# A change to a kernel

A Trainium2 kernel in raw Bass for eight cores. Each change is traced through the code before it is run; then its result is given, and at the end why.

## The inputs

From the reference program:

~~~python
kernel_name = 'mk_seq_preln_d1_jaxref_1024_4da2b6'
~~~

The reference program's inputs, by name, type and shape, before any split over the cores:

~~~text
L0_attn_hidden_states: float32 [8, 2048, 1024]
L0_attn_Wq: float32 [1024, 1024]
L0_attn_bq: float32 [1024]
L0_attn_Wk: float32 [1024, 1024]
L0_attn_bk: float32 [1024]
L0_attn_Wv: float32 [1024, 1024]
L0_attn_bv: float32 [1024]
L0_attn_Wo: float32 [1024, 1024]
L0_attn_bo: float32 [1024]
L0_ffn_wqkv: float32 [2, 1024, 1536]
L0_ffn_q_scale: float32 [2, 64]
L0_ffn_k_scale: float32 [2, 64]
L0_ffn_wo: float32 [2, 512, 1024]
L0_ffn_ln_g: float32 [2, 1024]
L0_ffn_ln_b: float32 [2, 1024]
L0_ffn_w1: float32 [2, 1024, 5460]
L0_ffn_b1: float32 [2, 5460]
L0_ffn_w2: float32 [2, 2730, 1024]
L0_ffn_b2: float32 [2, 1024]
~~~

## The kernel

This version passes the check below. Parts that the changes do not touch are left out, as marked.

~~~python
import contextlib
import numpy as np
import ml_dtypes
import concourse.bass as bass
import concourse.mybir as mybir
from concourse.bass_utils import run_bass_kernel_spmd
F32 = mybir.dt.float32
BF16 = mybir.dt.bfloat16
AF = mybir.ActivationFunctionType
ALU = mybir.AluOpType
AX = mybir.AxisListType
BF = ml_dtypes.bfloat16
N = 2048
DM = 1024
NT = 16
# ... lines 16 to 42 left out
def _inner_xpos_tables():
# ... lines 44 to 50 left out
    scale = base[None, :] ** power[:, None]
    scale = np.concatenate([scale, scale], -1)
    return (np.cos(freqs) * scale, np.sin(freqs) * scale,
            np.cos(freqs) / scale, np.sin(freqs) / scale)
# ... lines 55 to 65 left out
def host_constants():
# ... lines 67 to 76 left out
    c["mats"] = np.concatenate([np.eye(128), _two_heads(R_O.T), _two_heads(_rot_half_mat().T),
                                _two_heads(np.ones((64, 64))), np.full((128, 128), 1.0 / DM)],
# ... lines 79 to 131 left out
class Sem:
    def __init__(self, handle, table, known):
        self.handle, self.table, self.known, self.count = handle, table, known, 0
    def up(self, *key, by=1):
        self.count += by
        self.table[key] = self.count
        return self.handle, by
    def at(self, *key):
        return self.handle, self.table[key] if self.known else 1
# ... lines 141 to 150 left out
LAST_UNIT = (2, 7, 12, 17)
def build_program(values, known):
    nc = bass.Bass("TRN2", target_bir_lowering=False)
    x_d = nc.dram_tensor("x", [N, DM], F32, kind="ExternalInput").ap()
    out_d = nc.dram_tensor("out", [N, DM], F32, kind="ExternalOutput").ap()
    x1s_d = nc.dram_tensor("x1s", [N, DM], F32, kind="Internal").ap()
    consts = host_constants()
    dconst = {nm: nc.dram_tensor("c_" + nm, list(a.shape),
                                 BF16 if a.dtype == BF else F32,
                                 kind="ExternalInput").ap()
              for nm, a in consts.items()}
    wshapes = {
        "wq_t": (8, 128, 1024), "wk_t": (8, 128, 1024), "wv_r": (8, 128, 1024),
        "wo_r": (8, 128, 1024), "par": (128, 160), "bv_rep": (128, 1024), "bo_rep": (128, 1024),
        "wqkv_qk": (2, 8, 128, 1024), "wv_i": (2, 8, 128, 512),
        "wo_i": (2, 4, 128, 1024), "w1a_t": (2, NU - 1, 128, 1024),
        "w1g_t": (2, NU - 1, 128, 1024), "w1l_t": (2, 1, 128, 1024),
        "w2_t": (2, 8, 128, NU * 128),
        "qks_rep": (128, 256),
    }
    dw = {nm: nc.dram_tensor(nm, list(sh), F32, kind="ExternalInput").ap()
          for nm, sh in wshapes.items()}
    stack = contextlib.ExitStack()
    def SB(name, shape, dt, where=stack):
        return where.enter_context(nc.sbuf_tensor(name, shape, dt)).ap()
    def PSUM(name, shape, dt):
        return stack.enter_context(nc.psum_tensor(name, shape, dt)).ap()
    def sem(name):
        return Sem(stack.enter_context(nc.semaphore(name)), values.setdefault(name, {}), known)
    def ring(name, n):
        return [sem(f"{name}{i}") for i in range(n)]
    with stack:
        SC = [PSUM("SC0", [128, 1024], F32), PSUM("SC1", [128, 1024], F32)]
        CX = PSUM("CX", [128, 1024], F32)
        FL = PSUM("FL", [128, 1024], F32)
        BANK = [t[:, h * 512:(h + 1) * 512] for t in (SC[0], SC[1], CX, FL) for h in range(2)]
        mats = SB("mats", [128, 640], BF16); matsf = SB("matsf", [128, 256], F32)
        idb, R_OT, R_IT, hsum, mean = [mats[:, i * 128:(i + 1) * 128] for i in range(5)]
        idf, swap = matsf[:, 0:128], matsf[:, 128:256]
        par = SB("params", [128, 160], F32)
        bq_sb, bk_sb = par[:, 0:8], par[:, 8:16]
        layers = lambda a, n: par[:, a:a + 2 * n].rearrange("p (l n) -> p l n", l=2)
# ... lines 193 to 198 stand in the diff
        lnv = SB("lnv", [128, 2], F32); rstd = SB("rstd", [128, 2], F32)
        qmax = SB("qmax", [128, 8], F32); qk2 = SB("qk2", [128, 2], F32)
# ... lines 201 to 207 stand in the diff
        hT = SB("hT", [128, DC, N], BF16, outer)
        SB("pad1", [128, 32], BF16, outer)
        cosO = SB("cosO", [128, N], BF16, outer); sinO = SB("sinO", [128, N], BF16, outer)
        qraw = [SB(f"qraw{i}", [128, 512], BF16, outer) for i in range(2)]
        sq = [SB(f"sq{i}", [128, 512], BF16, outer) for i in range(2)]
        t1 = [SB(f"t1_{i}", [128, 512], F32, outer) for i in range(2)]
        fourth = contextlib.ExitStack()
        xt3 = SB("xt3", [128, 1024], F32, fourth)
        fourth.close()
        t2 = [SB(f"t2_{i}", [128, 512], F32, outer) for i in range(2)]
        b_rep = SB("b_rep", [128, 1024], F32, outer)
# ... lines 219 to 225 stand in the diff
        lden = SB("lden", [128, 512], F32, outer); rden = SB("rden", [128, 512], F32, outer)
        h0 = SB("h0", [128, 1024], F32, outer)
        h1 = [h0.bitcast(BF16)[:, i * 1024:(i + 1) * 1024] for i in range(2)]
        SB("pad2", [128, 1024], BF16, outer)
        qks = SB("qks", [128, 256], F32, outer); qka = SB("qka", [128, 256], F32, outer)
        tiles = contextlib.ExitStack()
        xt = [SB(f"xt{i}", [128, 1024], F32, tiles) for i in range(3)]
        tiles.close()
        wqk = [SB(f"wqk{i + 1}", [128, 2, 1024], BF16, outer) for i in range(3)]
        outer.close()
        inner = contextlib.ExitStack()
        xfT = SB("xfT", [128, DC, 2052], F32, inner)
        xb = SB("xb", [128, DC, 2052], BF16, inner)
        tab = contextlib.ExitStack()
        cq8 = SB("cq8", [128, N], BF16, tab); sq8 = SB("sq8", [128, N], BF16, tab)
        ckb = SB("ckb", [128, N], BF16, tab); skb = SB("skb", [128, N], BF16, tab)
        tab.close()
        w1 = [SB(f"w1_{i}", [128, 1024], BF16, inner) for i in range(5)]
        x2 = [SB(f"x2_{i}", [128, 512], BF16, inner) for i in (6, 7)]
        xc = [SB(f"xc{i}", [128, 512], F32, inner) for i in range(2)]
        att = contextlib.ExitStack()
        CAi = SB("CAi", [128, 512], F32, att); CBi = SB("CBi", [128, 512], F32, att)
        rdi = SB("rdi", [128, 512], F32, att)
        qri = [SB(f"qri{i}", [128, 512], BF16, att) for i in range(2)]
        wvi_st = contextlib.ExitStack()
        wvi = SB("wvi", [128, DC, 512], BF16, wvi_st)
        wvi_st.close()
        Ei = [SB(f"Ei{i}", [128, 2, 512], BF16, att) for i in range(4)]
        att.close()
        fin = contextlib.ExitStack()
        xr = [SB(f"xr{i}", [128, 1024], F32, fin) for i in range(4)]
        fin.close()
        hn = SB("hn", [128, DC, 1024], BF16, inner)
        vst = contextlib.ExitStack()
        vi = SB("vi", [128, NT, 4, 3, 64], BF16, vst)
        cxi = SB("cxi", [128, 4, N], BF16, vst)
        qi1 = SB("qi1", [128, N], BF16, vst); ki1 = SB("ki1", [128, N], BF16, vst)
        wqi = [SB(f"wqi{i}", [128, 1024], BF16, vst) for i in range(3)]
        wst = contextlib.ExitStack()
        qi0 = SB("qi0", [128, N], BF16, wst); ki0 = SB("ki0", [128, N], BF16, wst)
        wst.close()
        woi = SB("woi", [128, 4, 1024], BF16, vst)
# ... lines 268 to 283 left out
        XS = [ctxT.bitcast(F32)[:, i, :] for i in range(8)]
# ... lines 285 to 287 left out
        cst = sem("const_loaded"); idl = sem("idb_loaded"); ini = sem("memset_done"); vones = sem("va_ones")
# ... lines 289 to 291 left out
        wv_ld = ring("wv_loaded", 8); v_mm = sem("v_mm"); v_ev = sem("v_evicted")
        bvr = sem("bv_loaded")
        def sp_x_tile(e, t):
            if t >= 8:
                e.wait_ge(*h_rdy.at(t - 8))
            e.dma_start(XS[t % 8], x_d[t * 128:(t + 1) * 128, :]).then_inc(*x_ld[t % 8].up(t, by=16))
        def sp_ln1(e):
            sp_x_tile(e, 0)
            e.dma_start(mats, dconst["mats"]).then_inc(*idl.up("idb", by=16))
            for t in (1, 2, 3, 4):
                sp_x_tile(e, t)
            e.dma_start(b_rep, dw["bv_rep"]).then_inc(*bvr.up("bv", by=16))
            sp_x_tile(e, 5)
            e.dma_start(par, dw["par"]).then_inc(*cst.up("par", by=16))
            sp_x_tile(e, 6)
            e.dma_start(cosO, dconst["cosO"]).then_inc(*cst.up("cos", by=16))
            e.dma_start(sinO, dconst["sinO"]).then_inc(*cst.up("sin", by=16))
            sp_x_tile(e, 7)
            e.dma_start(matsf, dconst["matsf"]).then_inc(*cst.up("matsf", by=16))
            e.dma_start(qks, dw["qks_rep"]).then_inc(*cst.up("all", by=16))
            for t in range(8, NT):
# ... lines 313 to 318 left out
                           src[:, i * 512:(i + 1) * 512]).then_inc(*bst.up(ph, t, i))
            e.wait_ge(*bst.at(ph, t, 1))
            e.bn_aggr(bnm[:, t % 2, :], bns[:, t % 2, :]).then_inc(*bst.up(ph, t))
        def act_row_rstd(e, ph, t):
            e.wait_ge(*bst.at(ph, t))
            e.activation(lnv[:, t % 2:t % 2 + 1], bnm[:, t % 2, 1:2], AF.Ln,
                         bias=eps5).then_inc(*rlv.up(ph, t))
            e.wait_ge(*rlv.at(ph, t))
            e.activation(rstd[:, t % 2:t % 2 + 1], lnv[:, t % 2:t % 2 + 1], AF.Exp,
                         scale=-0.5).then_inc(*rrs.up(ph, t))
        def dve_ln1(e):
            e.memset(eps5, 1e-5).then_inc(*ini.up("eps5"))
            e.memset(eps18, 1e-18).then_inc(*ini.up("eps18"))
            e.memset(ln125, float(np.log(0.125))).then_inc(*ini.up("ln125"))
            for t in range(NT + 7):
                if t < NT:
                    e.wait_ge(*x_ld[t % 8].at(t))
                    dve_row_stats(e, 0, t, XS[t % 8])
                if 1 <= t <= NT:
                    dve_ln1_apply(e, t - 1)
                s, r = divmod(t - 7, 4)
                if t >= 10 and r == 3:
                    for j in (2 * s, 2 * s + 1):
                        dve_qk_max(e, 0, j)
                if 6 <= t < NT + 6:
                    if t == 6:
                        e.wait_ge(*bvr.at("bv"))
                    dve_v_evict(e, t - 6)
                if 7 <= t and s < 4:
                    for j in (2 * s, 2 * s + 1):
                        if r == 0:
                            dve_qk_raw(e, 0, j)
                        elif r == 1:
                            dve_qk_sin(e, 0, j)
            dve_bound(e, 0)
        def dve_ln1_apply(e, t):
            e.wait_ge(*rrs.at(0, t))
            if t >= 2:
                e.wait_ge(*h_tp.at(t - 2))
            e.tensor_scalar(h1[t % 2], XS[t % 8], bnm[:, t % 2, 0:1], rstd[:, t % 2:t % 2 + 1],
                            ALU.subtract, ALU.mult).then_inc(*h_rdy.up(t))
        def dve_v_evict(e, t):
# ... lines 361 to 367 stand in the diff
            e.wait_ge(*rlv.at("tables"))
            for t in range(NT + 1):
                if t < NT:
                    act_row_rstd(e, 0, t)
                if t >= 1:
                    e.wait_ge(*h_tp.at(t - 1))
                    e.copy(hT[:, :, (t - 1) * 128:t * 128],
                           TP1[(t - 1) % 2].rearrange("p (c n) -> p c n", c=DC)).then_inc(*hT_ev.up(t - 1))
            act_bound(e, 0)
        TP1 = [BANK[4].bitcast(BF16), BANK[5].bitcast(BF16)]
        def pool_ln1(e):
            for h in range(2):
                for c in range(0, DC, 2):
                    e.dma_start(wvo[:, c:c + 2, h * 512:(h + 1) * 512],
# ... lines 382 to 388 stand in the diff
                if s == 1:
                    for g in (1, 2, 3):
                        pool_wqk(e, g)
                for j in (2 * s, 2 * s + 1):
                    pool_qk_sum(e, 0, j)
            for c in range(DC):
                if c == 0:
                    e.wait_ge(*v_mm.at(NT - 1, 1))
                e.dma_start(wvo[:, c, :], dw["wo_r"][c]).then_inc(*wo_ld.up(c, by=16))
        def pe_v(e, t):
            for h in range(2):
                if t >= 2:
                    e.wait_ge(*v_ev.at(t - 2, h))
                for c in range(DC):
                    if t == 0 and c % 2 == 0:
                        e.wait_ge(*wv_ld[4 * h + c // 2].at("wv"))
                    i = e.matmul(SC[t % 2][:, h * 512:(h + 1) * 512], HT(c, t * 128, 128),
                                 wvo[:, c, h * 512:(h + 1) * 512], start=c == 0, stop=c == 7)
                i.then_inc(*v_mm.up(t, h))
        def pe_ln1(e):
            e.wait_ge(*idl.at("idb"))
            for t in range(NT + 6):
                s, r = divmod(t - 5, 4)
                if t >= 9 and r == 0:
                    for j in (2 * s - 2, 2 * s - 1):
                        pe_qk_norm(e, 0, j)
                if t < NT:
                    e.wait_ge(*h_rdy.at(t))
                    if t >= 2:
                        e.wait_ge(*hT_ev.at(t - 2))
                    for c in range(DC):
                        i = e.transpose(TP1[t % 2][:, c * 128:(c + 1) * 128],
                                        h1[t % 2][:, c * 128:(c + 1) * 128], idb)
                    i.then_inc(*h_tp.up(t))
                if 4 <= t < NT + 4:
                    e.wait_ge(*hT_ev.at(t - 4))
                    pe_v(e, t - 4)
                if t >= 5 and s < 4:
                    for j in (2 * s, 2 * s + 1):
                        if r == 0:
                            pe_qk_proj(e, 0, j, 0, 8)
                        elif r == 2:
# ... lines 431 to 441 left out
        def pool_wqk(e, g):
            for i, nm in ((0, "wq_t"), (1, "wk_t")):
                if g >= 4:
                    e.wait_ge(*qk_mm.at(g - 3, 6 + i))
                e.dma_start(wqk_of(g)[:, i, :], dw[nm][g]).then_inc(*wqk_ld[i][g % 4].up(g, by=16))
        def pe_qk_proj(e, g, j, c0, c1):
            s, i = divmod(j, 2)
            if c0 == 0:
# ... lines 450 to 453 left out
                elif g >= 1:
# ... lines 455 to 463 left out
        def dve_qk_raw(e, g, j):
# ... lines 465 to 469 left out
            e.tensor_scalar(qraw[i], FLB[i], b, None, ALU.add, ALU.bypass).then_inc(*qk_raw.up(g, j, 0))
            if j >= 2:
                e.wait_ge(*qk_out.at(g, j - 2))
            elif g >= 1:
                e.wait_ge(*qk_out.at(g - 1, j + 6))
            e.scalar_tensor_tensor(t1[i], FLB[i], b, cosO[:, s * 512:(s + 1) * 512], ALU.add,
                                   ALU.mult).then_inc(*qk_raw.up(g, j, 1))
# ... lines 477 to 479 left out
        def dve_qk_sin(e, g, j):
            s, i = divmod(j, 2)
            e.wait_ge(*qk_rot.at(g, j))
            e.tensor_tensor(t2[i], FLB[i], sinO[:, s * 512:(s + 1) * 512],
                            ALU.mult).then_inc(*qk_sin.up(g, j))
        def pool_qk_square(e, g, j):
# ... lines 486 to 489 left out
            elif g >= 1:
                e.wait_ge(*qk_nrm.at(g - 1, j + 6))
            e.tensor_tensor(sq[i], qraw[i], qraw[i], ALU.mult).then_inc(*qk_sq.up(g, j))
        def pool_qk_sum(e, g, j):
# ... lines 494 to 497 left out
            e.tensor_tensor((qT, kT)[i][g % 2][:, s * 512:(s + 1) * 512], t1[i], t2[i],
                            ALU.add).then_inc(*qk_out.up(g, j))
# ... lines 500 to 508 left out
            e.tensor_reduce(qmax[:, 4 * i + s:4 * i + s + 1], FLB[i], AX.X,
                            ALU.max).then_inc(*qk_max.up(g, j))
        def dve_bound(e, g):
            e.wait_ge(*qk_max.at(g, 7))
            if g >= 1:
                e.wait_ge(*bd_p.at(g - 1))
            e.tensor_reduce(qk2, qmax.rearrange("p (i s) -> p i s", i=2), AX.X,
                            ALU.max).then_inc(*bd_q.up(g))
            e.wait_ge(*bd_q.at(g))
            if g >= 1:
                e.wait_ge(*bd_n.at(g - 1))
            e.tensor_tensor(pmax[:, 0:1], qk2[:, 0:1], qk2[:, 1:2], ALU.mult).then_inc(*bd_p.up(g))
            e.wait_ge(*bd_sw.at(g))
            e.tensor_tensor(pmax[:, 1:2], pmax[:, 0:1], FL[:, 0:1], ALU.max).then_inc(*bd_m.up(g))
            e.wait_ge(*bd_e.at(g))
            if g >= 2:
                e.wait_ge(*ex.at(g - 2, 63))
            e.tensor_scalar(negB[:, g % 2:g % 2 + 1], pmax[:, 3:4], -1.0, None, ALU.mult,
                            ALU.bypass).then_inc(*bd_n.up(g))
        def pe_bound(e, g):
            e.wait_ge(*bd_p.at(g))
            e.matmul(FL[:, 0:1], swap, pmax[:, 0:1], start=True, stop=True).then_inc(*bd_sw.up(g))
        def act_bound(e, g):
            e.wait_ge(*bd_m.at(g))
            e.activation(pmax[:, 2:3], pmax[:, 1:2], AF.Ln).then_inc(*bd_l.up(g))
            e.wait_ge(*bd_l.at(g))
            e.activation(pmax[:, 3:4], pmax[:, 2:3], AF.Exp, bias=ln125, scale=0.5).then_inc(*bd_e.up(g))
        sc_mm = sem("scores"); ex = sem("exp"); cx_mm = sem("ctx_mm"); cx_ev = sem("ctx_evicted")
        dn_l = sem("den_ln"); dn_r = sem("den_recip"); cx_out = sem("ctx_out")
        def pe_score(e, g, n):
            s, kc = divmod(n, 16)
            if g >= 1 or n >= 2:
                e.wait_ge(*ex.at(*(g, n - 2) if n >= 2 else (g - 1, n + 62)))
            if n == 0:
                e.wait_ge(*qk_out.at(g, 7))
            for h in range(2):
                p = slice(64 * h, 64 * h + 64)
                m = e.matmul(SC[n % 2][:, h * 512:(h + 1) * 512], kT[g % 2][p, kc * 128:(kc + 1) * 128],
                             qT[g % 2][p, s * 512:(s + 1) * 512], start=True, stop=True)
            m.then_inc(*sc_mm.up(g, n))
        def v_ones(v, t, g, h):
            return v[:, t, g, h:h + 2, :].rearrange("p a d -> p (a d)")
# ... lines 551 to 561 stand in the diff
            e.wait_ge(*v_ev.at(NT - 1, 1))
            e.wait_ge(*vones.at("ones"))
            for g in range(DC):
                for n in range(64):
                    pe_score(e, g, n)
                    if g + 1 < DC:
                        j, r = divmod(n, 7)
                        if r == 2 and j >= 1 and j <= 8:
                            pe_qk_rot(e, g + 1, j - 1)
                        if r == 4 and j >= 1 and j <= 8:
                            pe_qk_norm(e, g + 1, j - 1)
                        if j < 8:
                            c0 = r + 1 if r else 0
                            pe_qk_proj(e, g + 1, j, c0, r + 2)
                        if n == 63:
                            pe_bound(e, g + 1)
                    r = n % 16
                    behind = (3, 2) if r == 1 else () if r == 2 else (3,)
                    for d in behind:
                        if n >= d:
                            pe_ctx(e, g, n - d)
                        elif g >= 1:
                            pe_ctx(e, g - 1, n - d + 64)
            for n in (61, 62, 63):
                pe_ctx(e, 7, n)
        def act_exp(e, g, n):
# ... lines 588 to 634 stand in the diff
                    if n % 16 == 2 and (g or n >= 16):
                        dve_ctx_evict(e, *(g, n // 16 - 1) if n >= 16 else (g - 1, 3))
                    if g + 1 < DC:
                        j, r = divmod(n, 7)
                        if r == 0 and j >= 1 and j <= 8:
                            dve_qk_raw(e, g + 1, j - 1)
                        if r == 2 and j >= 1 and j <= 8:
# ... lines 642 to 652 stand in the diff
                for j in range(8):
                    pool_qk_square(e, g, j)
                    pool_qk_sum(e, g, j)
                if g + 3 < DC:
                    pool_wqk(e, g + 3)
        bor = sem("bo_loaded"); xbo = sem("x_plus_bo"); wo_mm = sem("wo_mm"); x1 = sem("x1_sum")
        x1_st = ring("x1_stored", 4); xo_ld = ring("x_again", 4); h0_rdy = sem("h0_ready"); h0_tp = sem("h0_transposed")
        xf_ev = sem("xf_evicted"); xb_rdy = sem("xb_ready"); col0 = sem("col0_zero")
        tab_ld = sem("tables_loaded")
        def sp_tables(e, l):
            for sb, nm in ((cq8, "cq8"), (sq8, "sq8"), (ckb, "ckb"), (skb, "skb")):
                e.dma_start(sb, dconst[nm]).then_inc(*tab_ld.up(l, by=16))
        XT = xt + [xt3]
        def sp_x_again(e, t):
            if t >= 4:
                e.wait_ge(*x1_st[t % 4].at(t - 4))
                e.wait_ge(*h0_rdy.at(t - 4))
            e.dma_start(XT[t % 4], x_d[t * 128:(t + 1) * 128, :]).then_inc(*xo_ld[t % 4].up(t, by=16))
        def sp_oproj(e):
            e.wait_ge(*v_ev.at(NT - 1, 1))
            e.dma_start(b_rep, dw["bo_rep"]).then_inc(*bor.up("bo", by=16))
            e.wait_ge(*qk_mm.at(7, 7))
            for t in range(3):
                sp_x_again(e, t)
            e.wait_ge(*qk_out.at(7, 7))
            e.wait_ge(*qk_nrm.at(7, 7))
            sp_tables(e, 0)
            for t in range(NT):
                if t + 3 < NT:
                    sp_x_again(e, t + 3)
                e.wait_ge(*x1.at(t, 1))
                e.dma_start(x1s_d[t * 128:(t + 1) * 128, :], XT[t % 4]).then_inc(*x1_st[t % 4].up(t, by=16))
        def pool_oproj(e):
            e.wait_ge(*cx_mm.at(7, 3))
# ... lines 687 to 693 stand in the diff
            for t in range(NT + 3):
                if t < NT:
                    e.wait_ge(*xo_ld[t % 4].at(t))
                    e.tensor_tensor(XT[t % 4], XT[t % 4], b_rep, ALU.add).then_inc(*xbo.up(t))
                if t >= 3:
                    e.wait_ge(*xf_ev.at(t - 3, 1))
                    n = 1 + (t - 3) * 128
                    e.tensor_copy(xb[:, :, n:n + 128], xfT[:, :, n:n + 128]).then_inc(*xb_rdy.up(t - 3))
        def pe_oproj(e):
            for t in range(NT + 2):
                if t < NT:
                    for h in range(2):
# ... lines 706 to 712 stand in the diff
                            m = e.matmul(SC[t % 2][:, h * 512:(h + 1) * 512], ctxT[:, c, t * 128:(t + 1) * 128],
                                         wvo[:, c, h * 512:(h + 1) * 512], start=c == 0, stop=c == 7)
                        m.then_inc(*wo_mm.up(t, h))
                if t >= 2:
                    e.wait_ge(*h0_rdy.at(t - 2))
# ... lines 718 to 724 stand in the diff
                    m.then_inc(*h0_tp.up(t - 2))
        def dve_oproj(e):
            for t in range(NT + 1):
                if t < NT:
                    e.wait_ge(*xbo.at(t))
                    for h in range(2):
                        e.wait_ge(*wo_mm.at(t, h))
                        sl = slice(h * 512, (h + 1) * 512)
                        e.tensor_tensor(XT[t % 4][:, sl], SC[t % 2][:, sl], XT[t % 4][:, sl],
                                        ALU.add).then_inc(*x1.up(t, h))
                    e.wait_ge(*x1.at(t, 1))
                    dve_row_stats(e, 1, t, XT[t % 4])
                if t >= 1:
                    e.wait_ge(*rrs.at(1, t - 1))
                    if t >= 2:
                        e.wait_ge(*h0_tp.at(t - 2))
                    e.tensor_scalar(h0, XT[(t - 1) % 4], bnm[:, (t - 1) % 2, 0:1],
                                    rstd[:, (t - 1) % 2:(t - 1) % 2 + 1], ALU.subtract,
                                    ALU.mult).then_inc(*h0_rdy.up(t - 1))
        def act_oproj(e):
            for t in range(NT + 2):
                if t < NT:
                    act_row_rstd(e, 1, t)
                if t >= 2:
                    e.wait_ge(*h0_tp.at(t - 2))
                    for i in range(2):
                        n = 1 + (t - 2) * 128
                        e.copy(xfT[:, 4 * i:4 * i + 4, n:n + 128],
                               (CX, FL)[t % 2][:, i * 512:(i + 1) * 512].rearrange(
                                   "p (c n) -> p c n", c=4)).then_inc(*xf_ev.up(t - 2, i))
        wvi_ld = sem("wvi_loaded"); wqi_ld = ring("wqi_loaded", 3)
        woi_ld = sem("woi_loaded")
        vi_mm = sem("vi_mm"); vi_evA = sem("vi_evicted_a"); vi_evB = sem("vi_evicted_b")
        vi_one = sem("vi_ones")
        qi_mm = sem("qi_mm"); qi_raw = sem("qi_raw"); qi_rot = sem("qi_rot"); qi_sin = sem("qi_sin")
        qi_sq = sem("qi_squared"); qi_nrm = sem("qi_norm"); qi_ln = sem("qi_norm_ln")
        qi_rn = sem("qi_rnorm"); qi_sum = sem("qi_sum"); qi_out = sem("qi_out")
        nbi = sem("inner_bound")
        def dve_inner_bound(e):
            e.wait_ge(*cst.at("all"))
            e.tensor_scalar(qka, qks, -1.0, None, ALU.mult, ALU.bypass).then_inc(*nbi.up("neg"))
            e.wait_ge(*nbi.at("neg"))
# ... lines 767 to 771 left out
            e.scalar_tensor_tensor(negBi, smax[:, 0:4:2], -8.0, smax[:, 1:4:2], ALU.mult,
                                   ALU.mult).then_inc(*nbi.up("all"))
        def pool_wvi(e, l):
            for c in range(DC):
                e.dma_start(wvi[:, c, :], dw["wv_i"][l, c]).then_inc(*wvi_ld.up(l, by=16))
        def pool_wqi(e, l, h):
# ... lines 778 to 781 left out
            e.dma_start(wqi[slot], dw["wqkv_qk"][l, 4 * i + p]).then_inc(*wqi_ld[slot].up(l, h, by=16))
        def pool_woi(e, l):
            e.wait_ge(*si_mm.at(l, 53))
            for p in range(4):
                e.dma_start(woi[:, p, :], dw["wo_i"][l, p]).then_inc(*woi_ld.up(l, by=16))
        def pool_vi_ones(e, l):
            if l == 0:
                e.wait_ge(*wo_mm.at(NT - 1, 1))
# ... lines 790 to 792 left out
        def pe_vi(e, l, t):
            if l == 0:
                if t == 0:
                    e.wait_ge(*x1.at(NT - 1, 1))
                e.wait_ge(*xb_rdy.at(t))
            elif t == 0:
                e.wait_ge(*w2_xb.at(l - 1, 0, 7, 1))
            elif t == 8:
# ... lines 801 to 818 left out
        def pe_qi_proj(e, l, p, j, c0, c1):
            s, i = divmod(j, 2)
            before = prev_pair(l, p, j)
            if c0 == 0:
                if j < 2:
                    e.wait_ge(*wqi_ld[(8 * l + j % 2 + 2 * p) % 3].at(l, 2 * p + i))
                    if p == 0:
                        e.wait_ge(*(w2_add.at(l - 1, 1, 7, 1) if l else xf_ev.at(NT - 1, 1)))
                if j < 2 and p == 0 and l == 0:
                    e.wait_ge(*xb_rdy.at(3))
                elif p == 0 and l == 0:
                    e.wait_ge(*xb_rdy.at(4 * s + 3))
                elif p == 0 and l == 1 and s >= 2:
                    e.wait_ge(*w2_xb.at(l - 1, 1, 7, 1))
                if before:
                    e.wait_ge(*qi_ln.at(*before))
                    e.wait_ge(*qi_sin.at(*before))
# ... lines 836 to 840 left out
        def dve_qi_raw(e, l, p, j):
            s, i = divmod(j, 2)
            before = prev_pair(l, p, j)
            e.wait_ge(*qi_mm.at(l, p, j))
            if before:
                e.wait_ge(*qi_sq.at(*before))
                e.wait_ge(*qi_out.at(*before))
            e.tensor_copy(qri[i], FLB[i]).then_inc(*qi_raw.up(l, p, j, 0))
            e.scalar_tensor_tensor(u1[i], FLB[i], (qs_sb, ks_sb)[i][:, l:l + 1],
                                   (cq8, ckb)[i][:, s * 512:(s + 1) * 512], ALU.mult,
                                   ALU.mult).then_inc(*qi_raw.up(l, p, j))
# ... lines 852 to 854 left out
        def dve_qi_sin(e, l, p, j):
            s, i = divmod(j, 2)
            before = prev_pair(l, p, j)
            e.wait_ge(*qi_rot.at(l, p, j))
            if before:
                e.wait_ge(*qi_sum.at(*before))
            e.scalar_tensor_tensor(u2[i], FLB[i], (qsr_sb, ksr_sb)[i][:, l:l + 1],
                                   (sq8, skb)[i][:, s * 512:(s + 1) * 512], ALU.mult,
                                   ALU.mult).then_inc(*qi_sin.up(l, p, j))
        def pool_qi_square(e, l, p, j):
            before = prev_pair(l, p, j)
            e.wait_ge(*qi_raw.at(l, p, j, 0))
            if before:
                e.wait_ge(*qi_nrm.at(*before))
            e.tensor_tensor(sqi[j % 2], qri[j % 2], qri[j % 2], ALU.mult).then_inc(*qi_sq.up(l, p, j))
# ... lines 870 to 873 left out
        def act_qi_rnorm(e, l, p, j):
            before = prev_pair(l, p, j)
            e.wait_ge(*qi_nrm.at(l, p, j))
            if before:
                e.wait_ge(*qi_out.at(*before))
            e.activation(rn[j % 2], FLB[j % 2], AF.Ln, bias=eps18).then_inc(*qi_ln.up(l, p, j))
            e.wait_ge(*qi_ln.at(l, p, j))
            e.activation(rn[j % 2], rn[j % 2], AF.Exp, scale=-0.5).then_inc(*qi_rn.up(l, p, j))
        def pool_qi_sum(e, l, p, j):
            e.wait_ge(*qi_sin.at(l, p, j))
            e.tensor_tensor(u1[j % 2], u1[j % 2], u2[j % 2], ALU.add).then_inc(*qi_sum.up(l, p, j))
        def dve_qi_out(e, l, p, j):
# ... lines 886 to 890 left out
            e.tensor_tensor((qi, ki)[i][p % 2][:, s * 512:(s + 1) * 512], u1[i], rn[i],
                            ALU.mult).then_inc(*qi_out.up(l, p, j))
# ... lines 893 to 943 left out
        def pe_iscore(e, l, M):
# ... lines 945 to 947 left out
            else:
                e.wait_ge(*vi_evA.at(l, NT - 2))
                e.wait_ge(*vi_evB.at(l, NT - 1))
            if m in FIRST_UNIT:
                e.wait_ge(*qi_out.at(l, p, 2 * s + 1))
            for kc, q0, n, col, w in parts:
                for h in range(2):
                    r = slice(64 * h, 64 * h + 64)
                    q = s * 512 + q0
                    i = e.matmul(SC[M % 2][:, h * 512 + col:h * 512 + col + n],
                                 ki[p % 2][r, kc * 128:(kc + 1) * 128], qi[p % 2][r, q:q + n],
                                 start=True, stop=True)
            i.then_inc(*si_mm.up(l, M))
        def act_iexp(e, l, M):
# ... lines 962 to 965 left out
            src = SC[M % 2].rearrange("p (h n) -> p h n", h=2)
            e.activation(Ei[M % 4][:, :, 0:width], src[:, :, 0:width], AF.Exp,
                         bias=negBi[:, l:l + 1]).then_inc(*ei.up(l, M))
        def pool_mask(e, l, M):
# ... lines 970 to 978 left out
            msk.up(l, M, by=0)
        def pe_ictx(e, l, M):
# ... lines 981 to 986 left out
            for k, (kc, q0, n, col, w) in enumerate(parts):
                for h in range(2):
                    i = e.matmul(CX[:, h * 512 + q0:h * 512 + q0 + n], v_ones(vi, kc, p, h),
# ... lines 990 to 994 left out
        def dve_ictx_evict(e, l, p, s):
            e.wait_ge(*ci_mm.at(l, p, s))
            before = (l, p, s - 1) if s else (l, p - 1, 3) if p else None
            if before:
                e.wait_ge(*ci_out.at(*before, 1))
                e.wait_ge(*di_r.at(*before))
            e.tensor_copy(CAi, CX[:, 0:512]).then_inc(*ci_ev.up(l, p, s, 0))
            e.tensor_copy(CBi, CX[:, 512:1024]).then_inc(*ci_ev.up(l, p, s))
        def act_irecip(e, l, p, s):
            before = (l, p, s - 1) if s else (l, p - 1, 3) if p else None
            e.wait_ge(*ci_ev.at(l, p, s))
            if before:
                e.wait_ge(*ci_out.at(*before, 1))
            e.activation(rdi[0:64, :], CAi[64:128, :], AF.Ln).then_inc(*di_l.up(l, p, s, 0))
            e.activation(rdi[64:128, :], CBi[0:64, :], AF.Ln).then_inc(*di_l.up(l, p, s, 1))
            e.wait_ge(*di_l.at(l, p, s, 1))
            e.activation(rdi, rdi, AF.Exp, scale=-1.0).then_inc(*di_r.up(l, p, s))
        def dve_ictx_scale(e, l, p, s):
            e.wait_ge(*di_r.at(l, p, s))
            e.wait_ge(*ci_ev.at(l, p, s))
            for h, c in ((0, CAi), (1, CBi)):
                r = slice(64 * h, 64 * h + 64)
                e.tensor_tensor(cxi[r, p, s * 512:(s + 1) * 512], c[r, :], rdi[r, :],
                                ALU.mult).then_inc(*ci_out.up(l, p, s, h))
# ... lines 1019 to 1022 left out
        def pe_iwo(e, l, s, c):
# ... lines 1024 to 1030 left out
            elif s == 3 or c >= 4:
# ... lines 1032 to 1036 left out
        def dve_iwo_add(e, l, s, c):
            e.wait_ge(*wi_mm.at(l, s, c))
            x = xfT[:, c, 1 + s * 512:1 + (s + 1) * 512]
            e.tensor_tensor(x, wo_bank(s, c), x, ALU.add).then_inc(*wi_add.up(l, s, c))
        def pool_iwo_cast(e, l, s, c):
            e.wait_ge(*wi_add.at(l, s, c))
            sl = slice(1 + s * 512, 1 + (s + 1) * 512)
# ... lines 1044 to 1126 left out
        def act_square(e, l, s, c):
# ... lines 1128 to 1130 left out
            elif l:
                e.wait_ge(*ln_sm.at(l - 1, 3))
            e.activation(x2[c], XB(c, s * 512, 512), AF.Square).then_inc(*ln_x2.up(l, s, c))
        def pe_ln_sums(e, l, s):
            ps = (CX, FL)[s % 2]
            if s == 0:
                e.wait_ge(*ci_ev.at(l, 3, 3))
            elif s == 1:
# ... lines 1139 to 1148 left out
        def dve_ln_var(e, l, s):
            ps = (CX, FL)[s % 2]
# ... lines 1151 to 1155 left out
            e.scalar_tensor_tensor(rs[s % 2], ps[:, 512:1024], 1e-5, rs[s % 2], ALU.add,
                                   ALU.subtract).then_inc(*ln_vr.up(l, s))
        def act_ln_rstd(e, l, s):
# ... lines 1159 to 1163 left out
            e.activation(rs[s % 2], rs[s % 2], AF.Ln).then_inc(*ln_ln.up(l, s))
            e.wait_ge(*ln_ln.at(l, s))
            e.activation(rs[s % 2], rs[s % 2], AF.Exp, scale=-0.5).then_inc(*ln_rs.up(l, s))
# ... lines 1167 to 1174 left out
        def pool_ln_center(e, l, ms, k):
            s, c = LN_ORDER[ms][k]
            before = ln_before(l, ms, k)
            e.wait_ge(*ln_mu.at(l, s))
            e.wait_ge(*wi_add.at(l, s, c))
            if before:
                e.wait_ge(*hn_rdy.at(*before))
# ... lines 1182 to 1185 left out
        def dve_ln_scale(e, l, ms, k):
# ... lines 1187 to 1189 left out
            e.tensor_tensor(xc[k % 2], xc[k % 2], rs[s % 2], ALU.mult).then_inc(*ln_xm.up(l, s, c))
        def act_ln_out(e, l, ms, k):
# ... lines 1192 to 1195 left out
            e.activation(hn[:, c, (s % 2) * 512:(s % 2 + 1) * 512], xc[k % 2], AF.Identity,
                         bias=lnb_sb[:, l, c:c + 1], scale=lng_sb[:, l, c:c + 1]).then_inc(*hn_rdy.up(l, s, c))
# ... lines 1198 to 1234 left out
        def pool_w1(e, l, ms, k):
# ... lines 1236 to 1240 left out
            elif ms:
                e.wait_ge(*f_a.at(l, 0, NU - 1, 1))
            src = dw["w1l_t"][l, 0] if u == NU - 1 else dw[("w1a_t", "w1g_t")[i]][l, u]
            e.dma_start(w1[slot], src).then_inc(*w1_ld[slot].up(l, ms, k, by=16))
        def pool_w2(e, l, ms, k):
# ... lines 1246 to 1248 left out
            elif ms:
                e.wait_ge(*w2_mm.at(l, 0, 7))
            gq, hb = divmod(k, 2)
            e.dma_start(w2[slot], dw["w2_t"][l, gq][:, hb * 1408:(hb + 1) * 1408]).then_inc(
                *w2_ld[slot].up(l, ms, k, by=16))
        def pe_ffn_in(e, l, ms):
            for u in range(NU):
                for hf in range(2):
                    for i, f in ((0, f_a), (1, f_g))[:1 if u == NU - 1 else 2]:
                        k = 2 * u + i
                        slot = ((2 * l + ms) * W1_TILES + k) % 5
                        ps = SC[i][:, hf * 512:(hf + 1) * 512]
# ... lines 1261 to 1264 left out
                        elif ms == 0:
# ... lines 1266 to 1274 left out
        def act_ffn_in(e, l, ms):
            for u in range(NU):
                for hf in range(2):
# ... lines 1278 to 1280 left out
                    if u < NU - 1:
                        e.wait_ge(*f_g.at(l, ms, u, hf))
                        e.activation(gg[hf], SC[1][:, hf * 512:(hf + 1) * 512], AF.Gelu,
                                     bias=b1g_sb[:, l, u:u + 1]).then_inc(*f_gl.up(l, ms, u, hf))
                    else:
                        e.wait_ge(*f_a.at(l, ms, u, hf))
                        e.activation(gg[hf][0:64, :], SC[0][64:128, hf * 512:(hf + 1) * 512], AF.Gelu,
                                     bias=b1g_sb[64:128, l, u:u + 1]).then_inc(*f_gl.up(l, ms, u, hf))
# ... lines 1289 to 1294 left out
        def dve_ffn_in(e, l, ms):
            for u in range(NU):
                for hf in range(2):
                    e.wait_ge(*f_gl.at(l, ms, u, hf))
                    e.wait_ge(*f_a.at(l, ms, u, hf))
                    r = slice(0, 64 if u == NU - 1 else 128)
                    if u == NU - 1:
                        e.wait_ge(*h2_z.at(l))
                    e.scalar_tensor_tensor(h2[r, u, hf * 512:(hf + 1) * 512],
                                           SC[0][r, hf * 512:(hf + 1) * 512], b1a_sb[r, l, u:u + 1],
                                           gg[hf][r, :], ALU.add, ALU.mult).then_inc(*f_h.up(l, ms, u, hf))
# ... lines 1306 to 1315 left out
        def w2_bank(gq, hf):
            return (CX, FL)[gq % 2][:, hf * 512:(hf + 1) * 512]
        def pe_ffn_out(e, l, ms):
            for gq in range(DC):
                if gq >= 2:
                    e.wait_ge(*w2_add.at(l, ms, gq - 2, 1))
                elif ms:
# ... lines 1323 to 1325 left out
                for hb in range(2):
# ... lines 1327 to 1329 left out
                    for hf in range(2):
# ... lines 1331 to 1338 left out
                        elif hf == 1:
                            m.then_inc(*w2_hd.up(l, ms, k))
                w2_mm.up(l, ms, gq, by=0)
        def dve_ffn_out(e, l, ms):
            for gq in range(DC):
                for hf in range(2):
# ... lines 1345 to 1347 left out
                    e.scalar_tensor_tensor(x, w2_bank(gq, hf), b2_sb[:, l, gq:gq + 1], x, ALU.add,
                                           ALU.add).then_inc(*w2_add.up(l, ms, gq, hf))
# ... lines 1350 to 1355 left out
        def pool_ffn_out(e, l, ms):
# ... lines 1357 to 1377 left out
            elif l == 0:
# ... lines 1379 to 1383 left out
        def sp_final(e):
            e.wait_ge(*f_a.at(1, 1, NU - 1, 1))
            for t in range(NT + 2):
                if t < NT:
                    if t >= 4:
                        e.wait_ge(*o_st[t % 4].at(t - 4))
                    e.dma_start(xr[t % 4], x1s_d[t * 128:(t + 1) * 128, :]).then_inc(*xr_ld[t % 4].up(t, by=16))
                if t >= 2:
                    e.wait_ge(*f_o.at(t - 2, 1))
                    e.dma_start(out_d[(t - 2) * 128:(t - 1) * 128, :],
                                xr[(t - 2) % 4]).then_inc(*o_st[(t - 2) % 4].up(t - 2, by=16))
            for t in range(NT - 4, NT):
                e.wait_ge(*o_st[t % 4].at(t))
        def pe_final(e):
            for t in range(NT):
# ... lines 1399 to 1403 left out
                for c in range(DC):
                    m = e.transpose(SC[t % 2][:, c * 128:(c + 1) * 128],
                                    xfT[:, c, 1 + t * 128:1 + (t + 1) * 128], idf)
                m.then_inc(*f_tp.up(t))
        def dve_final(e):
            for t in range(NT):
                e.wait_ge(*xr_ld[t % 4].at(t))
                e.wait_ge(*f_tp.at(t))
                for h in range(2):
                    sl = slice(h * 512, (h + 1) * 512)
                    e.tensor_tensor(xr[t % 4][:, sl], SC[t % 2][:, sl], xr[t % 4][:, sl],
                                    ALU.add).then_inc(*f_o.up(t, h))
# ... lines 1416 to 1498 left out
~~~

## The check

Each version is built for the chip and then run in the instruction-level simulator with its race detector on. The run must end, and the outputs must be finite and agree with the reference within bounds. A version can fail by a data race, a semaphore race, a deadlock, NaN or inf, wrong values, a read of memory that it has not written, or a refusal by the build. The simulator fills memory that was never written with NaN and refuses most reads of bytes that still belong to an earlier tile. The race detector takes semaphore waits and drains, with what follows from them, as order. Queue order serves between TensorE's matmuls and transposes, except in the row-tile case below; on another engine it does not order a compute instruction's write after an earlier compute instruction's read, whatever the distance. It also counts as data races, when nothing orders them, two engines on one PSUM bank and 32-partition quadrant, reads included; two matmuls from different row tiles of one tiling mode into one bank and quadrant; and two Pool instructions in which different Q7 cores both read or both write the same 16 partitions, the cores being counted from each operand's start partition. A wait on an engine's compute instruction covers its earlier compute instructions. Most reads of SBUF or PSUM bytes last written under another tensor's name are refused, padding included.

## Change 1, to the kernel above

~~~diff
--- before.py
+++ after.py
@@ -193,6 +193,7 @@
         b1a_sb, b1g_sb, b2_sb = layers(16, NU), layers(60, NU), layers(104, 8)
         lng_sb, lnb_sb = layers(120, 8), layers(136, 8)
         qs_sb, qsr_sb, ks_sb, ksr_sb = [par[:, a:a + 2] for a in (152, 154, 156, 158)]
+        ones = SB("ones", [128, 32], BF16)
         eps5 = SB("eps5", [128, 1], F32); eps18 = SB("eps18", [128, 1], F32)
         ln125 = SB("ln125", [128, 1], F32)
         bns = SB("bns", [128, 2, 12], F32); bnm = SB("bnm", [128, 2, 2], F32)
@@ -201,7 +202,8 @@
         pmax = SB("pmax", [128, 4], F32); negB = SB("negB", [128, 2], F32)
         smax = SB("smax", [128, 4], F32); negBi = SB("negBi", [128, 2], F32)
         outer = contextlib.ExitStack()
-        va = SB("va", [128, NT, 8, 3, 64], BF16, outer)
+        va = SB("va", [128, NT, 8, 2, 64], BF16, outer)
+        E45 = [SB(f"E{i}", [128, 1024], BF16, outer) for i in (4, 5)]; SB("pad4", [128, 6144], BF16, outer)
         qT = [SB(f"qT{i}", [128, N], BF16, outer) for i in range(2)]
         kT = [SB(f"kT{i}", [128, N], BF16, outer) for i in range(2)]
         SB("pad0", [128, 64], BF16, outer)
@@ -219,7 +221,7 @@
         first = contextlib.ExitStack()
         wqk0 = SB("wqk0", [128, 2, 1024], BF16, first)
         first.close()
-        E = [SB(f"E{i}", [128, 1024], BF16, outer) for i in range(4)]
+        E = [SB(f"E{i}", [128, 1024], BF16, outer) for i in range(4)] + E45
         ctxT = SB("ctxT", [128, DC, N], BF16, outer)
         wvo = SB("wvo", [128, DC, 1024], BF16, outer)
         CA = SB("CA", [128, 512], F32, outer); CB = SB("CB", [128, 512], F32, outer)
@@ -361,7 +363,7 @@
             for h in range(2):
                 e.wait_ge(*v_mm.at(t, h))
                 pairs = lambda a: a[:, h * 512:(h + 1) * 512].rearrange("p (a d) -> p a d", a=8)
-                e.tensor_tensor(va[:, t, :, 2 * h, :], pairs(SC[t % 2]), pairs(b_rep), ALU.add).then_inc(*v_ev.up(t, h))
+                e.tensor_tensor(va[:, t, :, h, :], pairs(SC[t % 2]), pairs(b_rep), ALU.add).then_inc(*v_ev.up(t, h))
         def act_ln1(e):
             e.wait_ge(*ini.at("ln125"))
             e.activation(lnv[:, 0:1], eps5, AF.Ln).then_inc(*rlv.up("tables"))
@@ -382,7 +384,7 @@
                                 dw["wv_r"][c:c + 2, :, h * 512:(h + 1) * 512].rearrange("c p n -> p c n")
                                 ).then_inc(*wv_ld[4 * h + c // 2].up("wv", by=16))
             pool_wqk(e, 0)
-            e.memset(va[:, :, :, 1, :], 1.0).then_inc(*vones.up("ones"))
+            e.memset(ones, 1.0).then_inc(*vones.up("ones"))
             for s in range(4):
                 for j in (2 * s, 2 * s + 1):
                     pool_qk_square(e, 0, j)
@@ -551,11 +553,22 @@
         def pe_ctx(e, g, n):
             s, kc = divmod(n, 16)
             e.wait_ge(*ex.at(g, n))
+            if kc == 0 and (g or s):
+                e.wait_ge(*cx_ev.at(*((g, s - 1) if s else (g - 1, 3)), "ctx"))
             for h in range(2):
-                if kc == 0 and (g or s):
-                    e.wait_ge(*cx_ev.at(*((g, s - 1) if s else (g - 1, 3)), h))
-                m = e.matmul(CX[:, h * 512:(h + 1) * 512], v_ones(va, kc, g, h),
-                             E[n % 4][:, h * 512:(h + 1) * 512], start=kc == 0, stop=kc == 15)
+                m = e.matmul(CX[64 * h:64 * h + 64, 0:512], va[:, kc, g, h, :],
+                             E[(64 * g + n) % 6][:, h * 512:(h + 1) * 512], start=kc == 0, stop=kc == 15)
+            if kc == 15:
+                m.then_inc(*cx_mm.up(g, s, "ctx"))
+            if kc % 2 == 0:
+                return
+            if kc == 1 and (g or s):
+                e.wait_ge(*cx_ev.at(*((g, s - 1) if s else (g - 1, 3)), "den"))
+            for h in range(2):
+                for k in range(2):
+                    r = 64 * h + 32 * k
+                    m = e.matmul(CX[r:r + 32, 512:1024], ones, E[(64 * g + n - 1 + k) % 6][:, h * 512:(h + 1) * 512],
+                                 start=kc == 1, stop=kc == 15)
             if kc == 15:
                 m.then_inc(*cx_mm.up(g, s))
         def pe_outer(e):
@@ -588,47 +601,36 @@
             if n == 0:
                 e.wait_ge(*bd_n.at(g))
             e.wait_ge(*sc_mm.at(g, n))
-            e.activation(E[n % 4], SC[n % 2], AF.Exp, bias=negB[:, g % 2:g % 2 + 1],
+            e.activation(E[(64 * g + n) % 6], SC[n % 2], AF.Exp, bias=negB[:, g % 2:g % 2 + 1],
                          scale=0.125).then_inc(*ex.up(g, n))
-        def act_recip(e, g, s, part):
-            before = (g, s - 1) if s else (g - 1, 3) if g else None
-            if part == 0:
-                e.wait_ge(*cx_ev.at(g, s, 0))
-                if before:
-                    e.wait_ge(*dn_r.at(*before))
-                e.activation(lden[0:64, :], CA[64:128, :], AF.Ln).then_inc(*dn_l.up(g, s, 0))
-            elif part == 1:
-                e.wait_ge(*cx_ev.at(g, s, 1))
-                e.activation(lden[64:128, :], CB[0:64, :], AF.Ln).then_inc(*dn_l.up(g, s, 1))
-            else:
-                e.wait_ge(*dn_l.at(g, s, 1))
-                if before:
-                    e.wait_ge(*cx_out.at(*before, 1))
-                e.activation(rden, lden, AF.Exp, scale=-1.0).then_inc(*dn_r.up(g, s))
         def act_outer(e):
             for g in range(DC):
                 for n in range(64):
                     act_exp(e, g, n)
-                    if n % 16 in (4, 6, 8) and (g or n >= 16):
-                        act_recip(e, *((g, n // 16 - 1) if n >= 16 else (g - 1, 3)), n % 16 // 2 - 2)
                 if g + 1 < DC:
                     act_bound(e, g + 1)
-            for part in range(3):
-                act_recip(e, 7, 3, part)
         def dve_ctx_evict(e, g, s):
+            e.wait_ge(*cx_mm.at(g, s, "ctx"))
+            if g or s:
+                e.wait_ge(*cx_out.at(*(g, s - 1) if s else (g - 1, 3)))
+            e.tensor_copy(CA, CX[:, 0:512]).then_inc(*cx_ev.up(g, s, "ctx"))
             e.wait_ge(*cx_mm.at(g, s))
-            if g or s:
-                e.wait_ge(*cx_out.at(*(g, s - 1, 1) if s else (g - 1, 3, 1)))
-                e.wait_ge(*dn_r.at(*(g, s - 1) if s else (g - 1, 3)))
-            e.tensor_copy(CA, CX[:, 0:512]).then_inc(*cx_ev.up(g, s, 0))
-            e.tensor_copy(CB, CX[:, 512:1024]).then_inc(*cx_ev.up(g, s, 1))
+            for h in range(2):
+                e.tensor_copy(CB[64 * h:64 * h + 32, :], CX[64 * h:64 * h + 32, 512:1024]).then_inc(*dn_l.up(g, s, h))
+            for h in range(2):
+                e.wait_ge(*dn_l.at(g, s, h))
+                for k in range(2):
+                    r = 64 * h + 32 * k
+                    e.tensor_tensor(lden[r:r + 32, :], CX[64 * h + 32:64 * h + 64, 512:1024],
+                                    CB[64 * h:64 * h + 32, :], ALU.add).then_inc(*cx_ev.up(g, s, h, k))
+            cx_ev.up(g, s, "den", by=0)
+        def dve_ctx_recip(e, g, s, part):
+            c = slice(part * 128, (part + 1) * 128)
+            e.wait_ge(*cx_ev.at(g, s, "den"))
+            e.reciprocal(rden[:, c], lden[:, c]).then_inc(*dn_r.up(g, s, part))
         def dve_ctx_scale(e, g, s):
-            e.wait_ge(*dn_r.at(g, s))
-            e.wait_ge(*cx_ev.at(g, s, 1))
-            for h, c in ((0, CA), (1, CB)):
-                p = slice(64 * h, 64 * h + 64)
-                e.tensor_tensor(ctxT[p, g, s * 512:(s + 1) * 512], c[p, :], rden[p, :],
-                                ALU.mult).then_inc(*cx_out.up(g, s, h))
+            e.wait_ge(*dn_r.at(g, s, 3))
+            e.tensor_tensor(ctxT[:, g, s * 512:(s + 1) * 512], CA, rden, ALU.mult).then_inc(*cx_out.up(g, s))
         def dve_outer(e):
             for g in range(DC):
                 for n in range(64):
@@ -642,11 +644,15 @@
                             dve_qk_sin(e, g + 1, j - 1)
                         if r == 4 and j >= 1 and j <= 8:
                             dve_qk_max(e, g + 1, j - 1)
+                    if n % 16 in (4, 6, 8, 10) and (g or n >= 16):
+                        dve_ctx_recip(e, *(g, n // 16 - 1) if n >= 16 else (g - 1, 3), n % 16 // 2 - 2)
                     if n % 16 == 11 and (g or n >= 16):
                         dve_ctx_scale(e, *(g, n // 16 - 1) if n >= 16 else (g - 1, 3))
                 if g + 1 < DC:
                     dve_bound(e, g + 1)
             dve_ctx_evict(e, 7, 3)
+            for part in range(4):
+                dve_ctx_recip(e, 7, 3, part)
             dve_ctx_scale(e, 7, 3)
         def pool_outer(e):
             for g in range(1, DC):
@@ -687,7 +693,7 @@
             e.memset(xfT[:, :, 0:1], 0.0).then_inc(*col0.up("xf"))
             e.memset(xb[:, :, 0:1], 0.0).then_inc(*col0.up("xb"))
             pool_wvi(e, 0)
-            e.wait_ge(*cx_out.at(7, 3, 1))
+            e.wait_ge(*cx_out.at(7, 3))
             for h in range(3):
                 pool_wqi(e, 0, h)
             e.wait_ge(*bor.at("bo"))
@@ -706,7 +712,7 @@
                         if t >= 2:
                             e.wait_ge(*x1.at(t - 2, h))
                         if t % 4 == 0 and h == 0:
-                            e.wait_ge(*cx_out.at(7, t // 4, 1))
+                            e.wait_ge(*cx_out.at(7, t // 4))
                         for c in range(DC):
                             if t == 0 and h == 0:
                                 e.wait_ge(*wo_ld.at(DC - 1))
@@ -718,7 +724,7 @@
                     if t >= 4:
                         e.wait_ge(*xf_ev.at(t - 4, 1))
                     elif t == 2:
-                        e.wait_ge(*cx_ev.at(7, 3, 1))
+                        e.wait_ge(*cx_ev.at(7, 3, "den"))
                     for c in range(DC):
                         m = e.transpose((CX, FL)[t % 2][:, c * 128:(c + 1) * 128],
                                         h0[:, c * 128:(c + 1) * 128], idf)
~~~

### Trace

1. Hunks in order.
- `ones` [128,32] BF16, 64 B, enters the permanent stack.
- `va` loses its ones plane; E4, E5 and `pad4` follow it.
- `E` becomes a six-entry list.
- `dve_v_evict` writes plane `h`.
- Pool's memset fills `ones`.
- `pe_ctx` puts both heads' context in CX columns 0:512 and denominators in 512:1024.
- `act_exp` indexes modulo 6, and `act_recip` goes.
- `dve_ctx_evict`, `dve_ctx_recip` and `dve_ctx_scale` are new or rewritten.
- `cx_out` and `cx_ev` keys change in `pool_oproj` and `pe_oproj`.

2. Space. Old `va` was 16·8·3·64·2 = 49152 B. New: 32768 + 2·2048 + 12288 = 49152 B, so everything after it moves only by the 64 B of `ones`.
The visible outer stack in bytes:
- va group 49152, qT/kT 16384, pad0 128, hT 32768, pad1 64, cosO/sinO 8192;
- qraw/sq 4096, t1 4096, t2 4096, b_rep 4096, E0–3 8192, ctxT 32768, wvo 16384;
- CA/CB 4096, lden/rden 4096, h0 4096, pad2 2048, qks/qka 2048, wqk 12288.
The sum is 209088. The permanent part is 2944 for mats, matsf and par plus at most 480 for the small ones, each rounded up to a multiple of 32 B. That gives 212512, and 212576 with `ones`. The Trainium skill's SBUF page leaves about 208 KiB, so only a few hundred bytes remain. The inner stack's remaining allocations are in lines 268 to 283, which are left out.

3. V layout. Old `v_ones(va, kc, g, h)` took planes h and h+1, with values in plane 2h. New `va[:, t, :, h, :]` holds the same [a=8, d=64] values, and `va[:, kc, g, h, :]` is a [128,64] stationary operand. Both planes are written for every t; `v_ev.at(NT - 1, 1)` in `pe_outer` orders them. `ones` is written by Pool under its own name, and `vones.at("ones")` precedes the first `pe_ctx`. No unwritten read here.

4. PSUM groups. With h=0 the context lands in partitions 0–63 of bank 4, with h=1 in 64–127. Do the `start` flags erase one another? The zero region in the PSUM page is bank × written quadrants: {0,1} and {2,3}, disjoint. The denominators start at r = 0, 32, 64, 96, one quadrant each of bank 5, four independent groups. All use K=128, so there is one row tile. Each output is 512 fp32, one bank. Column starts of 0/64 suit the 64-column tiles, and 0/32/64/96 the 32-column tiles.

5. Denominator sums by hand. kc=0 returns early. At kc=1, k=0 reads E of n−1 and k=1 reads E of n, with start. At kc=15, chunks 14 and 15 close with stop. Quadrant 64h holds even chunks and 64h+32 the odd ones; their sum is the full denominator over 2048 keys. `ex.at(g, n)` also covers exp n−1.

6. Is an E slot overwritten too early? Exp n writes (64g+n)%6, last used by n−6. If n is even, E(n−6) is read last by the denominator matmuls in ctx(n−5). The only guard is `sc_mm.at(g, n)`. Ctx issued before score n:
- r=0: iteration n−1 (r=15) did n−4.
- r=1: through n−4.
- r=2: iteration n−1 did n−4 and n−3.
- r=3: iteration n−1 did none, n−2 (r=1) did n−4.
Always at least n−4, past n−5. Across g the index is continuous: g=1, n=0 is 64, slot 4, prior user 58; ctx(g=0, 59) ran at n=62. The wait on score n covers those earlier PE instructions, so the reuse is ordered.

7. CX against DVE. `dve_ctx_evict` waits for the "ctx" increment (odd counts 1, 3, ...), then copies bank 4 while PE may still write bank 5: different banks, no collision. It waits for `cx_mm.at(g, s)` before touching bank 5. PE's next kc=0 waits for `cx_ev` "ctx", so bank 4 is free; kc=1 waits for "den", whose by=0 entry equals the count after the fourth add. For s=0: ctx 1, adds 2–5, den 5; next ctx 6. Bank 5 is free by then. The first group reuses the TP1 banks, whose ACT readers are covered by `hT_ev.at(15)` in `pe_v(15)`.

8. DVE self-hazards, since queue order does not protect a write after a read.
- CA: rewritten after `cx_out` of the previous s, which read it.
- CB: earlier readers are the four adds, issued before that `cx_out`; the same wait covers them.
- lden: read by reciprocals, covered likewise.
- rden: read by the scale itself, covered.
RAW: each add waits `dn_l.at(g, s, h)`, reciprocal waits "den", scale waits part 3, which covers CA and parts 0–2. Only CB rows 0–31 and 64–95 are written, and only those are read.

9. Operand legality of the add: in0 is PSUM at partition 64h+32, in1 is SBUF at 64h, output SBUF at 64h or 64h+32. One PSUM tensor input is allowed. The quadrant rule in the Vector page concerns two SBUF inputs; here there is one. The two adds per h fill lden 64h..64h+63 with the same denominator, matching CA's head rows. The scale uses CA and rden both from partition 0.

10. Deadlock? DVE order: evict(prev) at n%16==2, recips at 4, 6, 8, 10, scale at 11. PE finishes ctx 15 at r=1 and needs "ctx" at r=3. Evict needs only PE's r=1 work and a scale issued nine slots after the previous evict. For g=1, n=2: evict(0,3) waits cx_out(0,2), issued at n=59. The tail runs evict(7,3), four recips, scale. `act_recip` removal takes its `cx_ev`, `dn_r`, `dn_l` and `cx_out` waits with it, but ACT no longer touches those buffers. No cycle.

11. Later aliases. E4/E5 sit at 32768–36864 of the xfT range. Pool's column-0 memset at c=4 begins at 32832, inside E4; it follows `cx_mm.at(7, 3)`, the last denominator matmul, so all reads are done. wvi covers exactly E0–3, after the same wait. wqi lies over CA, CB and lden, after `cx_out.at(7, 3)`, which covers the recips. `pe_oproj` at t=2 waits "den" before overwriting CX. ctxT reads wait `cx_out.at(7, t // 4)`. Those keys all exist.

12. Weighing. No fault is met on the printed lines. The riskiest new access is exp's rewrite of the six-slot ring against the delayed denominator read, closed by `e.wait_ge(*sc_mm.at(g, n))` with ctx(n−4) already issued. What remains is the unseen inner space and the builder's view of the mixed-partition add. The forecast is a pass.

Verdict before the run: it passes the check (chance of passing: 83 in 100).

### Result

The version passed the check. It also gave the right result on a Trainium2 chip.

## Why change 1 passed

A near version failed with a data race:

~~~text
RaceCondition: Single-core race (core 0)
WRITE(E0) without proper synchronization with prior op READ(E0) which is PE instruction #923, but this WRITE is only synchronized with PE instructions through #918.
Prior Instruction I-1267 :  PE Matmult out=[dt.float32@CX_set+512:[[1024, 32], [1, 512]]] in=[dt.bfloat16@E0_set:[[1024, 128], [1, 512]], dt.bfloat16@ones_set:[[32, 128], [1, 32]]] start_tensor_calc=False stop_tensor_calc=False tile_size=(128, 32) tile_position=(0, 0) 
[cut]
~~~

From that version to this one:

~~~diff
--- before.py
+++ after.py
@@ -558,5 +558,5 @@
             for h in range(2):
                 m = e.matmul(CX[64 * h:64 * h + 64, 0:512], va[:, kc, g, h, :],
-                             E[n % 6][:, h * 512:(h + 1) * 512], start=kc == 0, stop=kc == 15)
+                             E[(64 * g + n) % 6][:, h * 512:(h + 1) * 512], start=kc == 0, stop=kc == 15)
             if kc == 15:
                 m.then_inc(*cx_mm.up(g, s, "ctx"))
@@ -568,5 +568,5 @@
                 for k in range(2):
                     r = 64 * h + 32 * k
-                    m = e.matmul(CX[r:r + 32, 512:1024], ones, E[(n - 1 + k) % 6][:, h * 512:(h + 1) * 512],
+                    m = e.matmul(CX[r:r + 32, 512:1024], ones, E[(64 * g + n - 1 + k) % 6][:, h * 512:(h + 1) * 512],
                                  start=kc == 1, stop=kc == 15)
             if kc == 15:
@@ -602,5 +602,5 @@
                 e.wait_ge(*bd_n.at(g))
             e.wait_ge(*sc_mm.at(g, n))
-            e.activation(E[n % 6], SC[n % 2], AF.Exp, bias=negB[:, g % 2:g % 2 + 1],
+            e.activation(E[(64 * g + n) % 6], SC[n % 2], AF.Exp, bias=negB[:, g % 2:g % 2 + 1],
                          scale=0.125).then_inc(*ex.up(g, n))
         def act_outer(e):
~~~

The riskiest access is the exp rewrite of the E ring against the denominator matmul that reads an even chunk one `pe_ctx` later. The rule is the message's and the check's: the write must be ordered after the PE read by a wait, here `e.wait_ge(*sc_mm.at(g, n))`, which covers PE instructions only through that score. With `(64 * g + n) % 6` the prior user of a slot is always six chunks back, and its last read lies in at most ctx n−5. PE has always issued ctx n−4 before score n.

The near version used `n % 6`. 64 mod 6 is 4, so at a group boundary exp (g+1, 0) reuses E0, last used by chunk 60, only four back. Chunk 60's denominator read sits in `pe_ctx` of chunk 61, which runs in iteration n=0 after score (g+1, 0).

The message fits: a matmul with 32 output partitions at `tile_position=(0, 0)` from E0 with `ones`, that is h=0, k=0. After #918, likely the second score matmul, come two projections (by the call's range 0 to 2), two context matmuls, then #923. The three hunks all replace that index, and nothing else.

The trace in hindsight. Step 6 decided it: it ran the boundary with 64, slot 4 and prior user 58, and found ctx 59 already run at n=62. One phrase there is false, "The only guard is `sc_mm.at(g, n)`": at n=0 `bd_n.at(g)` also orders the write, since it follows `bd_sw`, whose PE matmul `pe_bound` is issued at n=63, after ctx 59. The conclusion stands. Step 7 misplaces a wait: `pe_v` holds no `hT_ev` wait, and `hT_ev.at(15)` is waited for in `pe_ln1`, just before it calls `pe_v` for tile 15; the order it claims holds. The sums 209088, 212512 and 212576 recount correctly. Step 2 left the inner stack open because its lines are left out; the build settles that space. Step 12's doubt about the mixed-partition add is settled by the pass and the chip run.

To carry over. When a ring's length does not divide the trip count of the loop that indexes it, check slot reuse at the outer-loop boundary against the last delayed reader, and which producer wait covers it.
